# A change to a kernel

A Trainium2 kernel in raw Bass. Each change is traced through the code before it is run; then its result is given, and at the end why.

## The inputs

The reference program's inputs, by name, type and shape:

~~~text
x: float32 [32, 256, 128]
adj: float32 [256, 256]
L0_gnn_Wg0: float32 [128, 128]
L0_gnn_bg0: float32 [128]
L0_gnn_Wg1: float32 [128, 128]
L0_gnn_bg1: float32 [128]
L0_gnn_Wih: float32 [4, 512, 128]
L0_gnn_Whh: float32 [4, 512, 128]
L0_gnn_bih: float32 [4, 512]
L0_gnn_bhh: float32 [4, 512]
L1_gnn_W: float32 [128, 384]
~~~

## The kernel

This version passes the check below. Parts that the changes do not touch are left out, as marked.

~~~python
from contextlib import ExitStack
import concourse.bass as bass
from concourse import mybir
from concourse.alu_op_type import AluOpType as ALU
F32 = mybir.dt.float32
F32R = mybir.dt.float32r
BF16 = mybir.dt.bfloat16
ACT = mybir.ActivationFunctionType
AX = mybir.AxisListType
P = 128
MASKED = -1.0e30
EPS = 1e-05
def wait(eng, sem, value):
    if isinstance(value, int) and value <= 0:
        return
    eng.wait_ge(sem, value)
def graph_kernel(nc, x, adj, Wg0, bg0, Wg1, bg1, Wih, Whh, bih, bhh, Wqkv, out):
    B, T, D = x.shape
    SKIPS, G4, _ = Wih.shape
    GATES = G4 // P
    TOK = B * T
    UNIT = 512
    UNITS = TOK // UNIT
    BU = UNIT // T
    C = T // P
    CH = TOK // P
    HEADS = 4
    HD = D // HEADS
    SCALE = float(HD) ** -0.5
    assert D == P and T == 256 and GATES == 4 and SKIPS == 4
    x_v = x.rearrange("b (c p) d -> p (b c) d", p=P)
    out_v = out.rearrange("b (c p) d -> p (b c) d", p=P)
    with ExitStack() as top:
        def sb(name, shape, dt, ctx=top):
            return ctx.enter_context(nc.sbuf_tensor(name, shape, dt))
        def sem(name, ctx=top):
            return ctx.enter_context(nc.semaphore(name))
        res = sb("res", [P, CH, D], F32)
        h_hi = sb("h_hi", [P, TOK], F32R)
        h_lo = sb("h_lo", [P, TOK], F32R)
        ident = sb("ident", [P, P], F32)
# ... lines 42 to 45 left out
        head_rows = sb("head_rows", [P, HEADS], F32)
# ... lines 47 to 53 left out
        with ExitStack() as st:
# ... lines 55 to 68 left out
            bias = sb("bias", [P, SKIPS * GATES], F32, st)
# ... lines 70 to 86 left out
            bank = st.enter_context(nc.psum_tensor("bank", [P, 8, UNIT], F32))
# ... lines 88 to 131 left out
            UNITS_OF = {1: TOK // UNIT, 2: TOK // 2 // UNIT, 3: B // BATCHES4, 4: TOK // 4 // UNIT}
            WIN3 = T // 3
            N_OF = {1: UNIT, 2: UNIT, 3: BATCHES4 * WIN3, 4: UNIT}
            ITERS = {p: UNITS_OF[p] // 2 for p in UNITS_OF}
            GATES_OF = {p: 3 + 4 * (p - 1) for p in UNITS_OF}
            GATE_BASE = {p: sum(ITERS[q] * GATES_OF[q] for q in range(1, p)) for p in UNITS_OF}
            STEP_BASE = {p: sum(ITERS[q] * q for q in range(1, p)) for p in UNITS_OF}
            LATER_BASE = {p: sum(ITERS[q] * (q - 1) for q in range(1, p)) for p in UNITS_OF}
            ORDER0 = [2, 0, 3]
            ORDER = [2, 0, 1, 3]
# ... lines 142 to 153 left out
            def gates_before(p, seq, t):
                return GATE_BASE[p] + seq * GATES_OF[p] + (0 if t == 0 else 3 + 4 * (t - 1))
# ... lines 156 to 184 left out
            def _(sp):
                per = CH // len(x_loaded)
                sp.dma_start(adj_nat[:], adj.rearrange("(c p) s -> p c s", p=P)).then_inc(adj_loaded, 16)
                sp.dma_start(res[:, 0:per, :], x_v[:, 0:per, :]).then_inc(x_loaded[0], 16)
                sp.dma_start(w_nat[:, 0], Wih.rearrange("l (g r) k -> r l g k", r=P)).then_inc(wih_loaded, 16)
                sp.dma_start(w_nat[:, 1], Whh.rearrange("l (g r) k -> r l g k", r=P)).then_inc(whh_loaded, 16)
                for k in range(1, len(x_loaded)):
                    sp.dma_start(res[:, k * per:(k + 1) * per, :],
                                 x_v[:, k * per:(k + 1) * per, :]).then_inc(x_loaded[k], 16)
                sp.dma_start(wqkv[:], Wqkv).then_inc(wqkv_loaded, 16)
                sp.wait_ge(wqkv_loaded, 16)
            @block.gpsimd
            def _(pool):
                pool.memset(ident[:], 0.0).then_inc(ident_made, 1)
                pool.memset(head_rows[:], 1.0).then_inc(rows_made, 1)
                pool.wait_ge(ident_made, 1)
                pool.affine_select(out=ident[:], in_=ident[:], compare_op=ALU.not_equal, fill=1.0, base=0,
                                   pattern=[[-1, P]], channel_multiplier=1).then_inc(ident_made, 1)
                pool.wait_ge(rows_made, 1)
                pool.affine_select(out=head_rows[:], in_=head_rows[:], compare_op=ALU.is_ge, fill=0.0, base=0,
                                   pattern=[[-HD, HEADS]], channel_multiplier=1).then_inc(rows_made, 1)
                pool.wait_ge(rows_made, 2)
                pool.affine_select(out=head_rows[:], in_=head_rows[:], compare_op=ALU.is_ge, fill=0.0, base=HD - 1,
                                   pattern=[[HD, HEADS]], channel_multiplier=-1).then_inc(rows_made, 1)
                def split_x(n, slot):
                    if not there(n):
                        return
                    pool.wait_ge(s_xh, n + 1)
                    wait(pool, s_ax, n - 1)
                    pool.tensor_tensor(x_lo[:, slot], res[:, bass.ds(n * BU * C, BU * C), :],
                                       x_hi[:, slot].bitcast(F32), ALU.subtract).then_inc(s_xl, 1)
                def split_hw(n, slot):
                    if not there(n):
                        return
                    pool.wait_ge(s_hwh, n + 1)
                    wait(pool, s_h2p, n - 1)
                    pool.tensor_tensor(hw_lo[:, slot], hw[:, slot], hw_hi[:, slot].bitcast(F32),
                                       ALU.subtract).then_inc(s_hwl, 1)
                def graph_round(r, slot):
                    split_x(r + 2, slot)
                    split_hw(r, slot)
                split_x(0, 0)
                split_x(1, 1)
                graph_rounds(pool, graph_round)
                def step(p, seq, slot, t):
                    n = steps_before(p, seq, t)
                    unit = seq * 2 + slot
                    pool.wait_ge(hi_done[slot], n + 1)
                    full = cut(hid[:, slot], p)
                    if t == p - 1:
                        dst, hi = tokens(h_lo, p, unit, t), tokens(h_hi, p, unit, t)
                    else:
                        dst, hi = cut(hid_lo[:, slot], p), cut(hid_hi[:, slot], p)
                    pool.tensor_tensor(dst, full, hi.bitcast(F32), ALU.subtract).then_inc(lo_done[slot], 1)
                lstm_steps(pool, step)
# ... lines 240 to 513 left out
        with ExitStack() as st:
            hsum = sb("hsum", [P, 2, UNIT], F32, st)
            stats = sb("stats", [P, 2, BU * C, 6], F32, st)
            moments = sb("moments", [P, 2, BU * C, 2], F32, st)
            neg_mean = sb("neg_mean", [P, CH], F32, st)
            var = sb("var", [P, CH], F32, st)
            std = sb("std", [P, CH], F32, st)
            quot = sb("quot", [P, CH], F32, st)
            rstd = sb("rstd", [P, CH], F32, st)
            shift = sb("shift", [P, CH], F32, st)
            y_in = sb("y_in", [P, 2, C, D], F32, st)
            yT = sb("yT", [P, 2, T], F32, st)
            qk_hi = sb("qk_hi", [P, 2, 2 * T], F32R, st)
            qk_lo = sb("qk_lo", [P, 2, 2 * T], F32R, st)
            kp_hi = sb("kp_hi", [P, 2, HEADS, T], F32R, st)
            kp_lo = sb("kp_lo", [P, 2, HEADS, T], F32R, st)
# ... lines 530 to 537 left out
            attn = sb("attn", [P, 2, C, D], F32, st)
            bank = st.enter_context(nc.psum_tensor("bank2", [P, 8, UNIT], F32))
            SCORE_BANKS = [(0, 0), (1, 0), (0, 1), (1, 1)]
            PSUM_PT, PSUM_QKV, PSUM_O = 4, 6, 7
            s_hsum = sem("s_hsum", st)
            s_hT = sem("s_hT", st)
            s_y = sem("s_y", st)
            s_stats = sem("s_stats", st)
            s_moments = sem("s_moments", st)
            var_made = sem("var_made", st)
            std_made = sem("std_made", st)
            rstd_steps = sem("rstd_steps", st)
            normed = sem("normed", st)
            y_staged = [sem(f"y_staged{s}", st) for s in range(2)]
            s_yT = sem("s_yT", st)
            yT_made = sem("yT_made", st)
            s_qk = sem("s_qk", st)
            qk_hi_made = sem("qk_hi_made", st)
            qk_lo_made = sem("qk_lo_made", st)
            kp_made = sem("kp_made", st)
            s_v = sem("s_v", st)
            v_made = sem("v_made", st)
            s_scores = sem("s_scores", st)
# ... lines 561 to 570 left out
            attn_made = sem("attn_made", st)
            sum_made = sem("sum_made", st)
            stats2 = sem("stats2", st)
            moments2 = sem("moments2", st)
            out_written = sem("out_written", st)
            PAIR = HEADS // 2
            def batch_rounds(eng, batch_round):
                for r in range(-1, 3):
                    batch_round(r, r % 2)
                with eng.Fori(0, (B - 4) // 2) as it:
                    batch_round(it * 2 + 3, 1)
                    batch_round(it * 2 + 4, 0)
                for r in range(B - 1, B + 2):
                    batch_round(r, r % 2)
            def here(n):
                return not isinstance(n, int) or 0 <= n < B
            def wait_apart(eng, sem, value):
                eng.wait_ge(ident_made, 2)
                eng.wait_ge(sem, value)
            def norm_scales(dve, base):
                dve.wait_ge(std_made, base + 1)
                dve.reciprocal(quot[:], std[:]).then_inc(rstd_steps, 1)
                dve.wait_ge(rstd_steps, 6 * base + 1)
                dve.tensor_tensor(rstd[:], quot[:], var[:], ALU.mult).then_inc(rstd_steps, 1)
                dve.wait_ge(rstd_steps, 6 * base + 2)
                dve.tensor_tensor(quot[:], rstd[:], std[:], ALU.add).then_inc(rstd_steps, 1)
                dve.wait_ge(rstd_steps, 6 * base + 3)
                dve.reciprocal(std[:], quot[:]).then_inc(rstd_steps, 1)
                dve.wait_ge(rstd_steps, 6 * base + 4)
                dve.tensor_scalar(rstd[:], std[:], 2.0, None, ALU.mult).then_inc(rstd_steps, 1)
                dve.wait_ge(rstd_steps, 6 * base + 5)
                dve.scalar_tensor_tensor(shift[:], neg_mean[:], 1.0, rstd[:], ALU.mult,
                                         ALU.mult).then_inc(rstd_steps, 1)
            def norm_chunk(eng, chunk, done):
                ap = res[:, bass.ds(chunk, 1), :]
                eng.tensor_scalar(ap, ap, rstd[:, bass.ds(chunk, 1)], shift[:, bass.ds(chunk, 1)], ALU.mult,
                                  ALU.add).then_inc(done, 1)
            block = st.enter_context(nc.Block())
            @block.sync
            def _(sp):
                sp.wait_ge(normed, CH)
                def batch_round(r, slot):
                    if here(r + 1):
                        n = r + 1
                        wait(sp, s_yT, n - 1)
                        sp.dma_start(y_in[:, 1 - slot], res[:, bass.ds(n * C, C), :]).then_inc(y_staged[1 - slot], 16)
                batch_rounds(sp, batch_round)
                per = CH // 8
                for k in range(8):
                    sp.wait_ge(normed, CH + (k + 1) * per)
                    sp.dma_start(out_v[:, k * per:(k + 1) * per, :],
                                 res[:, k * per:(k + 1) * per, :]).then_inc(out_written, 16)
                sp.wait_ge(out_written, 16 * 8)
            @block.gpsimd
            def _(pool):
                for n in range(2):
                    pool.tensor_tensor(hsum[:, n], h_hi[:, n * UNIT:(n + 1) * UNIT].bitcast(F32),
                                       h_lo[:, n * UNIT:(n + 1) * UNIT].bitcast(F32), ALU.add).then_inc(s_hsum, 1)
                with pool.Fori(1, UNITS // 2) as it:
                    for slot in range(2):
                        n = it * 2 + slot
                        pool.wait_ge(s_hT, n - 1)
                        pool.tensor_tensor(hsum[:, slot], h_hi[:, bass.ds(n * UNIT, UNIT)].bitcast(F32),
                                           h_lo[:, bass.ds(n * UNIT, UNIT)].bitcast(F32), ALU.add).then_inc(s_hsum, 1)
                def batch_round(r, slot):
                    if here(r + 1):
                        n, nxt = r + 1, 1 - slot
                        for pair in range(2):
                            heads = slice(pair * PAIR, (pair + 1) * PAIR)
                            rows = head_rows[:, heads].unsqueeze(2).broadcast_to([P, PAIR, T])
                            for part, made, dst in ((qk_hi, qk_hi_made, kp_hi), (qk_lo, qk_lo_made, kp_lo)):
                                pool.wait_ge(made, n + 1)
                                if pair == 0:
                                    wait(pool, s_scores, (n - 1) * 4)
                                k_b = part[:, nxt, T:2 * T].bitcast(F32).unsqueeze(1).broadcast_to([P, PAIR, T])
                                pool.tensor_tensor(dst[:, nxt, heads, :], k_b, rows, ALU.mult).then_inc(kp_made, 1)
                batch_rounds(pool, batch_round)
            @block.scalar
            def _(act):
                act.wait_ge(var_made, 2 * UNITS)
                act.activation(std[:], var[:], ACT.Sqrt).then_inc(std_made, 1)
                def scores_exp(r, slot, k):
                    if here(r):
                        c, pair = SCORE_BANKS[k]
                        if k == 0:
                            wait(act, s_probT, (r - 1) * 4)
                            wait(act, inv_made, r - 1)
                        act.wait_ge(bias_ready, r * 4 + k + 1)
                        for j in range(PAIR):
                            h = pair * PAIR + j
                            col = c * HEADS + h
                            ins = act.activation(prob[:, slot, c, h, :], bank[:, k, j * T:(j + 1) * T], ACT.Exp,
                                                 bias=exp_bias[:, slot, col:col + 1], scale=SCALE,
                                                 accum_out=prob_sum[:, slot, col:col + 1])
                        ins.then_inc(exp_done, 1)
                def batch_round(r, slot):
                    nxt = 1 - slot
                    if here(r + 1):
                        act.wait_ge(s_yT, r + 2)
                        wait(act, s_v, r)
                        act.activation(yT[:, nxt], bank[:, PSUM_QKV, 0:T], ACT.Copy).then_inc(yT_made, 1)
                    scores_exp(r - 1, nxt, 3)
                    scores_exp(r, slot, 0)
                    if here(r + 1):
                        act.wait_ge(s_qk, r + 2)
                        wait(act, s_scores, r * 4)
                        wait(act, kp_made, r * 4)
                        act.activation(qk_hi[:, nxt], bank[:, PSUM_QKV, :], ACT.Copy).then_inc(qk_hi_made, 1)
                    if here(r - 1):
                        for h in range(2, HEADS):
                            act.wait_ge(s_probT, (r - 1) * 4 + h + 1)
                            wait(act, s_o, r - 1)
                            act.activation(probT[:, h].rearrange("p c t -> p (c t)"), bank[:, PSUM_PT + h % 2, :],
                                           ACT.Copy).then_inc(probT_act, 1)
                    scores_exp(r, slot, 1)
                    scores_exp(r, slot, 2)
                    if here(r):
                        act.wait_ge(s_v, r + 1)
                        wait(act, s_o, r - 1)
                        act.activation(v[:, slot].rearrange("p c d -> p (c d)"), bank[:, PSUM_QKV, 0:C * D],
                                       ACT.Copy).then_inc(v_made, 1)
                    if here(r - 1):
                        act.wait_ge(s_o, r)
                        wait(act, s_oT, r - 1)
                        act.activation(oT[:], bank[:, PSUM_O, 0:T], ACT.Copy).then_inc(oT_made, 1)
                batch_rounds(act, batch_round)
                act.wait_ge(var_made, 2 * UNITS + 2 * B)
                act.activation(std[:], var[:], ACT.Sqrt).then_inc(std_made, 1)
            @block.vector
            def _(dve):
                def keep_moments(chunk, slot, count, done):
                    dve.tensor_scalar(var[:, bass.ds(chunk, count)], moments[:, slot, 0:count, 1], EPS, None,
                                      ALU.add).then_inc(done, 1)
                    dve.tensor_scalar(neg_mean[:, bass.ds(chunk, count)], moments[:, slot, 0:count, 0], -1.0, None,
                                      ALU.mult).then_inc(done, 1)
                def residual(n, slot):
                    chunks = BU * C
                    ap = res[:, bass.ds(n * chunks, chunks), :]
                    dve.wait_ge(s_hT, n + 1)
                    dve.scalar_tensor_tensor(ap, bank[:, PSUM_PT + slot, :].rearrange("p (c d) -> p c d", d=D), 0.5,
                                             ap, ALU.mult, ALU.add).then_inc(s_y, 1)
                    wait_apart(dve, s_y, n + 1)
                    for k in range(chunks):
                        ins = dve.bn_stats(stats[:, slot, k, :], res[:, bass.ds(n * chunks + k, 1), :])
                    ins.then_inc(s_stats, 1)
                    wait_apart(dve, s_stats, n + 1)
                    for k in range(chunks):
                        ins = dve.bn_aggr(moments[:, slot, k, :], stats[:, slot, k, :])
                    ins.then_inc(s_moments, 1)
                    dve.wait_ge(s_moments, n + 1)
                    keep_moments(n * chunks, slot, chunks, var_made)
                residual(0, 0)
                residual(1, 1)
                with dve.Fori(1, UNITS // 2) as it:
                    residual(it * 2, 0)
                    residual(it * 2 + 1, 1)
                dve.wait_ge(var_made, 2 * UNITS)
                norm_scales(dve, 0)
                dve.wait_ge(rstd_steps, 6)
                with dve.Fori(0, CH // 4) as it:
                    for k in range(4):
                        norm_chunk(dve, it * 4 + k, normed)
                def row_max(r, slot, k):
                    if here(r):
                        c, pair = SCORE_BANKS[k]
                        cols = slice(c * HEADS + pair * PAIR, c * HEADS + (pair + 1) * PAIR)
                        dve.wait_ge(s_scores, r * 4 + k + 1)
                        wait(dve, exp_done, (r - 1) * 4)
                        dve.tensor_reduce(neg_max[:, slot, cols], bank[:, k, :].rearrange("p (h t) -> p h t", t=T),
                                          AX.X, ALU.max, negate=True).then_inc(max_made, 1)
                        dve.wait_ge(max_made, r * 4 + k + 1)
                        dve.tensor_scalar(exp_bias[:, slot, cols], neg_max[:, slot, cols], SCALE, None,
                                          ALU.mult).then_inc(bias_ready, 1)
                def batch_round(r, slot):
                    nxt = 1 - slot
                    if here(r - 2):
                        dve.wait_ge(exp_done, (r - 1) * 4)
                        dve.reciprocal(inv_sum[:, slot], prob_sum[:, slot]).then_inc(inv_made, 1)
                    if here(r - 1):
                        for h in range(2):
                            dve.wait_ge(s_probT, (r - 1) * 4 + h + 1)
                            wait(dve, s_o, r - 1)
                            dve.tensor_copy(probT[:, h].rearrange("p c t -> p (c t)"),
                                            bank[:, PSUM_PT + h % 2, :]).then_inc(probT_dve, 1)
                    row_max(r, slot, 0)
                    if here(r + 1):
                        dve.wait_ge(qk_hi_made, r + 2)
                        wait(dve, s_scores, r * 4)
                        wait(dve, kp_made, r * 4)
                        dve.tensor_tensor(qk_lo[:, nxt], bank[:, PSUM_QKV, :], qk_hi[:, nxt].bitcast(F32),
                                          ALU.subtract).then_inc(qk_lo_made, 1)
                    if here(r - 2):
                        n = r - 2
                        dve.wait_ge(s_oT, r - 1)
                        dve.wait_ge(inv_made, r - 1)
                        dve.tensor_tensor(attn[:, slot].rearrange("p c (h d) -> p (c h) d", d=HD),
                                          bank[:, PSUM_O, T:2 * T].rearrange("p (g d) -> p g d", d=HD),
                                          inv_sum[:, slot].unsqueeze(2).broadcast_to([P, C * HEADS, HD]),
                                          ALU.mult).then_inc(attn_made, 1)
                        dve.wait_ge(attn_made, r - 1)
                        ap = res[:, bass.ds(n * C, C), :]
                        dve.tensor_tensor(ap, ap, attn[:, slot], ALU.add).then_inc(sum_made, 1)
                    row_max(r, slot, 1)
                    if here(r - 2):
                        n = r - 2
                        wait_apart(dve, sum_made, r - 1)
                        for c in range(C):
                            ins = dve.bn_stats(stats[:, slot, c, :], res[:, bass.ds(n * C + c, 1), :])
                        ins.then_inc(stats2, 1)
                    row_max(r, slot, 2)
                    if here(r - 2):
                        wait_apart(dve, stats2, r - 1)
                        for c in range(C):
                            ins = dve.bn_aggr(moments[:, slot, c, :], stats[:, slot, c, :])
                        ins.then_inc(moments2, 1)
                    row_max(r, slot, 3)
                    if here(r - 2):
                        dve.wait_ge(moments2, r - 1)
                        keep_moments((r - 2) * C, slot, C, var_made)
                batch_rounds(dve, batch_round)
                dve.wait_ge(var_made, 2 * UNITS + 2 * B)
                norm_scales(dve, 1)
                dve.wait_ge(rstd_steps, 12)
                with dve.Fori(0, CH // 4) as it:
                    for k in range(4):
                        norm_chunk(dve, it * 4 + k, normed)
            @block.tensor
            def _(pe):
                def back_transpose(n, slot):
                    pe.wait_ge(s_hsum, n + 1)
                    wait(pe, s_y, n - 1)
                    for k in range(BU * C):
                        last = pe.transpose(bank[:, PSUM_PT + slot, k * P:(k + 1) * P],
                                            hsum[:, slot, k * P:(k + 1) * P], ident[:])
                    last.then_inc(s_hT, 1)
                back_transpose(0, 0)
                back_transpose(1, 1)
                with pe.Fori(1, UNITS // 2) as it:
                    back_transpose(it * 2, 0)
                    back_transpose(it * 2 + 1, 1)
                def scores(r, slot, k):
                    if here(r):
                        c, pair = SCORE_BANKS[k]
                        heads = slice(pair * PAIR, (pair + 1) * PAIR)
                        wait(pe, exp_done, (r - 1) * 4 + k + 1)
                        pe.matmul(bank[:, k, :], ident_bf[:], mask[:, c, :].unsqueeze(1).broadcast_to([P, PAIR, T]),
                                  start=True, stop=False)
                        pe.wait_ge(qk_lo_made, r + 1)
                        pe.wait_ge(kp_made, r * 4 + 2 * pair + 2)
                        q_hi = qk_hi[:, slot, c * P:(c + 1) * P]
                        q_lo = qk_lo[:, slot, c * P:(c + 1) * P]
                        k_hi, k_lo = (a[:, slot, heads, :].rearrange("p h t -> p (h t)") for a in (kp_hi, kp_lo))
                        pe.matmul(bank[:, k, :], q_hi, k_hi, start=False, stop=False)
                        pe.matmul(bank[:, k, :], q_hi, k_lo, start=False, stop=False)
                        pe.matmul(bank[:, k, :], q_lo, k_hi, start=False, stop=True).then_inc(s_scores, 1)
                def prob_transposes(n, slot, h):
                    if here(n):
                        if h < 2:
                            pe.wait_ge(exp_done, n * 4 + 2)
                            wait(pe, probT_act, n * 2 - 1 + h)
                        else:
                            pe.wait_ge(exp_done, n * 4 + 4)
                            pe.wait_ge(probT_dve, n * 2 + h - 1)
                        for kc in range(C):
                            for c in range(C):
                                last = pe.transpose(bank[:, PSUM_PT + h % 2, kc * T + c * P:kc * T + (c + 1) * P],
                                                    prob[:, slot, c, h, kc * P:(kc + 1) * P], ident[:])
                        last.then_inc(s_probT, 1)
                def batch_round(r, slot):
                    nxt = 1 - slot
                    if here(r + 1):
                        pe.wait_ge(y_staged[nxt], 8 * (r + 1) + (8 if nxt else 16))
                        wait(pe, qk_lo_made, r + 1)
                        wait(pe, v_made, r)
                        for c in range(C):
                            last = pe.transpose(bank[:, PSUM_QKV, c * P:(c + 1) * P], y_in[:, nxt, c, :], ident[:])
                        last.then_inc(s_yT, 1)
                    prob_transposes(r - 1, nxt, 0)
                    prob_transposes(r - 1, nxt, 1)
                    scores(r, slot, 0)
                    if here(r - 2):
                        pe.wait_ge(oT_made, r - 1)
                        for c in range(C):
                            last = pe.transpose(bank[:, PSUM_O, T + c * P:T + (c + 1) * P], oT[:, c * P:(c + 1) * P],
                                                ident[:])
                        last.then_inc(s_oT, 1)
                    if here(r + 1):
                        pe.wait_ge(yT_made, r + 2)
                        for j in range(2):
                            last = pe.matmul(bank[:, PSUM_QKV, j * T:(j + 1) * T], wqkv[:, j * D:(j + 1) * D], yT[:, nxt],
                                             start=True, stop=True)
                        last.then_inc(s_qk, 1)
                    prob_transposes(r - 1, nxt, 2)
                    prob_transposes(r - 1, nxt, 3)
                    scores(r, slot, 1)
                    scores(r, slot, 2)
                    if here(r):
                        if here(r + 1):
                            pe.wait_ge(qk_lo_made, r + 2)
                        for c in range(C):
                            last = pe.matmul(bank[:, PSUM_QKV, c * D:(c + 1) * D], yT[:, slot, c * P:(c + 1) * P],
                                             wqkv[:, 2 * D:3 * D], start=True, stop=True)
                        last.then_inc(s_v, 1)
                    if here(r - 1):
                        pe.wait_ge(probT_dve, r * 2)
                        pe.wait_ge(probT_act, r * 2)
                        pe.wait_ge(v_made, r)
                        wait(pe, attn_made, r - 1)
                        for kc in range(C):
                            for h in range(HEADS):
                                rows = slice(h * HD, (h + 1) * HD)
                                last = pe.matmul(bank[rows, PSUM_O, 0:T], v[:, nxt, kc, rows], probT[:, h, kc, :],
                                                 start=(kc == 0), stop=(kc == C - 1))
                        last.then_inc(s_o, 1)
                    scores(r, slot, 3)
                batch_rounds(pe, batch_round)
_INS = ['x', 'adj', 'L0_gnn_Wg0', 'L0_gnn_bg0', 'L0_gnn_Wg1', 'L0_gnn_bg1', 'L0_gnn_Wih', 'L0_gnn_Whh',
        'L0_gnn_bih', 'L0_gnn_bhh', 'L1_gnn_W']
_OUTS = [((32, 256, 128), 'float32')]
def kernel(**inputs):
# ... lines 891 to 896 left out
    for name in _INS:
        a = _np.ascontiguousarray(inputs[name])
        arrays[f"in_{name}_dram"] = a
        args.append(nc.dram_tensor(f"in_{name}_dram", a.shape, _mybir.dt.from_np(a.dtype), kind="ExternalInput").ap())
    for i, (shape, dtype) in enumerate(_OUTS):
        dt = _mybir.dt.from_np(_np.dtype(dtype))
        args.append(nc.dram_tensor(f"out_{i}_dram", shape, dt, kind="ExternalOutput").ap())
# ... lines 904 to 908 left out
~~~

## The check

Each version is built for the chip and then run in the instruction-level simulator with its race detector on. The run must end, and the outputs must be finite and agree with the reference within bounds. A version can fail by a data race, a semaphore race, a deadlock, NaN or inf, wrong values, a read of memory that it has not written, or a refusal by the build. The simulator fills memory that was never written with NaN and refuses most reads of bytes that still belong to an earlier tile.

## Change 1, to the kernel above

~~~diff
--- before.py
+++ after.py
@@ -512,15 +512,16 @@
                                      False, True).then_inc(pre_done[slot], 1)
                 lstm_steps(pe, step)
         with ExitStack() as st:
-            hsum = sb("hsum", [P, 2, UNIT], F32, st)
-            stats = sb("stats", [P, 2, BU * C, 6], F32, st)
-            moments = sb("moments", [P, 2, BU * C, 2], F32, st)
-            neg_mean = sb("neg_mean", [P, CH], F32, st)
-            var = sb("var", [P, CH], F32, st)
-            std = sb("std", [P, CH], F32, st)
-            quot = sb("quot", [P, CH], F32, st)
-            rstd = sb("rstd", [P, CH], F32, st)
-            shift = sb("shift", [P, CH], F32, st)
+            hsum = sb("hsum", [P, 2, T], F32, st)
+            stats = sb("stats", [P, 2, 2 * C, 6], F32, st)
+            moments = sb("moments", [P, 2, 2 * C, 2], F32, st)
+            eps_col = sb("eps_col", [P, 1], F32, st)
+            log_var = sb("log_var", [P, 2 * C], F32, st)
+            root = sb("root", [P, 2 * C], F32, st)
+            root_sq = sb("root_sq", [P, 2 * C], F32, st)
+            root_err = sb("root_err", [P, 2 * C], F32, st)
+            root_fix = sb("root_fix", [P, 2 * C], F32, st)
+            rstd = sb("rstd", [P, 2, 2 * C], F32, st)
             y_in = sb("y_in", [P, 2, C, D], F32, st)
             yT = sb("yT", [P, 2, T], F32, st)
             qk_hi = sb("qk_hi", [P, 2, 2 * T], F32R, st)
@@ -542,12 +543,21 @@
             s_hsum = sem("s_hsum", st)
             s_hT = sem("s_hT", st)
             s_y = sem("s_y", st)
-            s_stats = sem("s_stats", st)
-            s_moments = sem("s_moments", st)
-            var_made = sem("var_made", st)
-            std_made = sem("std_made", st)
-            rstd_steps = sem("rstd_steps", st)
-            normed = sem("normed", st)
+            y_stats = sem("y_stats", st)
+            y_normed = sem("y_normed", st)
+            sum_made = sem("sum_made", st)
+            sum_stats = sem("sum_stats", st)
+            out_centred = sem("out_centred", st)
+            out_normed = sem("out_normed", st)
+            out_written = sem("out_written", st)
+            eps_set = sem("eps_set", st)
+            moments_made = sem("moments_made", st)
+            log_made = sem("log_made", st)
+            root_made = sem("root_made", st)
+            root_sq_made = sem("root_sq_made", st)
+            root_err_made = sem("root_err_made", st)
+            root_fix_made = sem("root_fix_made", st)
+            rstd_made = sem("rstd_made", st)
             y_staged = [sem(f"y_staged{s}", st) for s in range(2)]
             s_yT = sem("s_yT", st)
             yT_made = sem("yT_made", st)
@@ -569,86 +579,86 @@
             s_oT = sem("s_oT", st)
             inv_made = sem("inv_made", st)
             attn_made = sem("attn_made", st)
-            sum_made = sem("sum_made", st)
-            stats2 = sem("stats2", st)
-            moments2 = sem("moments2", st)
-            out_written = sem("out_written", st)
             PAIR = HEADS // 2
+            LEAD = 4
+            LAG = 3
             def batch_rounds(eng, batch_round):
-                for r in range(-1, 3):
+                for r in range(-LEAD, LAG + 2):
                     batch_round(r, r % 2)
-                with eng.Fori(0, (B - 4) // 2) as it:
-                    batch_round(it * 2 + 3, 1)
-                    batch_round(it * 2 + 4, 0)
-                for r in range(B - 1, B + 2):
+                with eng.Fori(0, (B - LEAD - LAG - 3) // 2) as it:
+                    batch_round(it * 2 + LAG + 2, 1)
+                    batch_round(it * 2 + LAG + 3, 0)
+                for r in range(B - LEAD - 1, B + LAG):
                     batch_round(r, r % 2)
             def here(n):
                 return not isinstance(n, int) or 0 <= n < B
-            def wait_apart(eng, sem, value):
+            def wait_apart(eng, *pairs):
                 eng.wait_ge(ident_made, 2)
-                eng.wait_ge(sem, value)
-            def norm_scales(dve, base):
-                dve.wait_ge(std_made, base + 1)
-                dve.reciprocal(quot[:], std[:]).then_inc(rstd_steps, 1)
-                dve.wait_ge(rstd_steps, 6 * base + 1)
-                dve.tensor_tensor(rstd[:], quot[:], var[:], ALU.mult).then_inc(rstd_steps, 1)
-                dve.wait_ge(rstd_steps, 6 * base + 2)
-                dve.tensor_tensor(quot[:], rstd[:], std[:], ALU.add).then_inc(rstd_steps, 1)
-                dve.wait_ge(rstd_steps, 6 * base + 3)
-                dve.reciprocal(std[:], quot[:]).then_inc(rstd_steps, 1)
-                dve.wait_ge(rstd_steps, 6 * base + 4)
-                dve.tensor_scalar(rstd[:], std[:], 2.0, None, ALU.mult).then_inc(rstd_steps, 1)
-                dve.wait_ge(rstd_steps, 6 * base + 5)
-                dve.scalar_tensor_tensor(shift[:], neg_mean[:], 1.0, rstd[:], ALU.mult,
-                                         ALU.mult).then_inc(rstd_steps, 1)
-            def norm_chunk(eng, chunk, done):
-                ap = res[:, bass.ds(chunk, 1), :]
-                eng.tensor_scalar(ap, ap, rstd[:, bass.ds(chunk, 1)], shift[:, bass.ds(chunk, 1)], ALU.mult,
-                                  ALU.add).then_inc(done, 1)
+                for semaphore, value in pairs:
+                    wait(eng, semaphore, value)
+            def tokens_of(n):
+                return res[:, bass.ds(n * C, C), :]
+            def scales_in(r):
+                return not isinstance(r, int) or r > -LEAD
+            def scale_columns(r):
+                return slice(0 if here(r + LEAD - 1) else C, 2 * C if here(r - LAG) else C)
+            def scale_round(r):
+                return r + LEAD
             block = st.enter_context(nc.Block())
             @block.sync
             def _(sp):
-                sp.wait_ge(normed, CH)
                 def batch_round(r, slot):
-                    if here(r + 1):
-                        n = r + 1
-                        wait(sp, s_yT, n - 1)
-                        sp.dma_start(y_in[:, 1 - slot], res[:, bass.ds(n * C, C), :]).then_inc(y_staged[1 - slot], 16)
+                    if here(r + LEAD - 1):
+                        n = r + LEAD - 1
+                        if isinstance(r, int):
+                            wait(sp, s_yT, n - 1)
+                        sp.wait_ge(y_normed, n + 1)
+                        sp.dma_start(y_in[:, 1 - slot], tokens_of(n)).then_inc(y_staged[1 - slot], 16)
+                    if here(r - LAG):
+                        n = r - LAG
+                        sp.wait_ge(out_normed, n + 1)
+                        sp.dma_start(out_v[:, bass.ds(n * C, C), :], tokens_of(n)).then_inc(out_written, 16)
                 batch_rounds(sp, batch_round)
-                per = CH // 8
-                for k in range(8):
-                    sp.wait_ge(normed, CH + (k + 1) * per)
-                    sp.dma_start(out_v[:, k * per:(k + 1) * per, :],
-                                 res[:, k * per:(k + 1) * per, :]).then_inc(out_written, 16)
-                sp.wait_ge(out_written, 16 * 8)
+                sp.wait_ge(out_written, 16 * B)
             @block.gpsimd
             def _(pool):
-                for n in range(2):
-                    pool.tensor_tensor(hsum[:, n], h_hi[:, n * UNIT:(n + 1) * UNIT].bitcast(F32),
-                                       h_lo[:, n * UNIT:(n + 1) * UNIT].bitcast(F32), ALU.add).then_inc(s_hsum, 1)
-                with pool.Fori(1, UNITS // 2) as it:
-                    for slot in range(2):
-                        n = it * 2 + slot
-                        pool.wait_ge(s_hT, n - 1)
-                        pool.tensor_tensor(hsum[:, slot], h_hi[:, bass.ds(n * UNIT, UNIT)].bitcast(F32),
-                                           h_lo[:, bass.ds(n * UNIT, UNIT)].bitcast(F32), ALU.add).then_inc(s_hsum, 1)
+                pool.memset(eps_col[:], EPS).then_inc(eps_set, 1)
+                def head_keys(n, slot, pair):
+                    heads = slice(pair * PAIR, (pair + 1) * PAIR)
+                    rows = head_rows[:, heads].unsqueeze(2).broadcast_to([P, PAIR, T])
+                    for part, made, dst in ((qk_hi, qk_hi_made, kp_hi), (qk_lo, qk_lo_made, kp_lo)):
+                        pool.wait_ge(made, n + 1)
+                        if pair == 0:
+                            wait(pool, s_scores, (n - 1) * 4)
+                        k_b = part[:, slot, T:2 * T].bitcast(F32).unsqueeze(1).broadcast_to([P, PAIR, T])
+                        pool.tensor_tensor(dst[:, slot, heads, :], k_b, rows, ALU.mult).then_inc(kp_made, 1)
                 def batch_round(r, slot):
+                    nxt = 1 - slot
+                    if here(r + LEAD):
+                        n = r + LEAD
+                        wait_apart(pool, (s_hT, n - 1))
+                        pool.tensor_tensor(hsum[:, slot], h_hi[:, bass.ds(n * T, T)].bitcast(F32),
+                                           h_lo[:, bass.ds(n * T, T)].bitcast(F32), ALU.add).then_inc(s_hsum, 1)
                     if here(r + 1):
-                        n, nxt = r + 1, 1 - slot
-                        for pair in range(2):
-                            heads = slice(pair * PAIR, (pair + 1) * PAIR)
-                            rows = head_rows[:, heads].unsqueeze(2).broadcast_to([P, PAIR, T])
-                            for part, made, dst in ((qk_hi, qk_hi_made, kp_hi), (qk_lo, qk_lo_made, kp_lo)):
-                                pool.wait_ge(made, n + 1)
-                                if pair == 0:
-                                    wait(pool, s_scores, (n - 1) * 4)
-                                k_b = part[:, nxt, T:2 * T].bitcast(F32).unsqueeze(1).broadcast_to([P, PAIR, T])
-                                pool.tensor_tensor(dst[:, nxt, heads, :], k_b, rows, ALU.mult).then_inc(kp_made, 1)
+                        head_keys(r + 1, nxt, 0)
+                    if here(r - 2):
+                        n = r - 2
+                        wait_apart(pool, (attn_made, n + 1))
+                        pool.tensor_tensor(tokens_of(n), tokens_of(n), attn[:, slot], ALU.add).then_inc(sum_made, 1)
+                    if here(r + 1):
+                        head_keys(r + 1, nxt, 1)
+                    if here(r - LAG):
+                        n = r - LAG
+                        mean = moments[:, nxt, C:2 * C, 0].unsqueeze(2).broadcast_to([P, C, D])
+                        scale = rstd[:, slot, C:2 * C].unsqueeze(2).broadcast_to([P, C, D])
+                        wait_apart(pool, (moments_made, scale_round(r)))
+                        pool.tensor_tensor(tokens_of(n), tokens_of(n), mean, ALU.subtract).then_inc(out_centred, 1)
+                        wait_apart(pool, (out_centred, n + 1), (rstd_made, scale_round(r)))
+                        pool.tensor_tensor(tokens_of(n), tokens_of(n), scale, ALU.mult).then_inc(out_normed, 1)
                 batch_rounds(pool, batch_round)
             @block.scalar
             def _(act):
-                act.wait_ge(var_made, 2 * UNITS)
-                act.activation(std[:], var[:], ACT.Sqrt).then_inc(std_made, 1)
+                act.wait_ge(eps_set, 1)
                 def scores_exp(r, slot, k):
                     if here(r):
                         c, pair = SCORE_BANKS[k]
@@ -670,66 +680,41 @@
                         wait(act, s_v, r)
                         act.activation(yT[:, nxt], bank[:, PSUM_QKV, 0:T], ACT.Copy).then_inc(yT_made, 1)
                     scores_exp(r - 1, nxt, 3)
-                    scores_exp(r, slot, 0)
                     if here(r + 1):
                         act.wait_ge(s_qk, r + 2)
                         wait(act, s_scores, r * 4)
                         wait(act, kp_made, r * 4)
                         act.activation(qk_hi[:, nxt], bank[:, PSUM_QKV, :], ACT.Copy).then_inc(qk_hi_made, 1)
+                    scores_exp(r, slot, 0)
                     if here(r - 1):
                         for h in range(2, HEADS):
                             act.wait_ge(s_probT, (r - 1) * 4 + h + 1)
                             wait(act, s_o, r - 1)
                             act.activation(probT[:, h].rearrange("p c t -> p (c t)"), bank[:, PSUM_PT + h % 2, :],
                                            ACT.Copy).then_inc(probT_act, 1)
-                    scores_exp(r, slot, 1)
-                    scores_exp(r, slot, 2)
                     if here(r):
                         act.wait_ge(s_v, r + 1)
                         wait(act, s_o, r - 1)
                         act.activation(v[:, slot].rearrange("p c d -> p (c d)"), bank[:, PSUM_QKV, 0:C * D],
                                        ACT.Copy).then_inc(v_made, 1)
+                    if scales_in(r):
+                        k, cols = scale_round(r), scale_columns(r)
+                        act.wait_ge(moments_made, k)
+                        wait(act, root_made, k - 1)
+                        act.activation(log_var[:, cols], moments[:, nxt, cols, 1], ACT.Ln,
+                                       bias=eps_col[:]).then_inc(log_made, 1)
+                        act.wait_ge(log_made, k)
+                        wait(act, rstd_made, k - 1)
+                        act.activation(root[:, cols], log_var[:, cols], ACT.Exp, scale=-0.5).then_inc(root_made, 1)
+                    scores_exp(r, slot, 1)
+                    scores_exp(r, slot, 2)
                     if here(r - 1):
                         act.wait_ge(s_o, r)
                         wait(act, s_oT, r - 1)
                         act.activation(oT[:], bank[:, PSUM_O, 0:T], ACT.Copy).then_inc(oT_made, 1)
                 batch_rounds(act, batch_round)
-                act.wait_ge(var_made, 2 * UNITS + 2 * B)
-                act.activation(std[:], var[:], ACT.Sqrt).then_inc(std_made, 1)
             @block.vector
             def _(dve):
-                def keep_moments(chunk, slot, count, done):
-                    dve.tensor_scalar(var[:, bass.ds(chunk, count)], moments[:, slot, 0:count, 1], EPS, None,
-                                      ALU.add).then_inc(done, 1)
-                    dve.tensor_scalar(neg_mean[:, bass.ds(chunk, count)], moments[:, slot, 0:count, 0], -1.0, None,
-                                      ALU.mult).then_inc(done, 1)
-                def residual(n, slot):
-                    chunks = BU * C
-                    ap = res[:, bass.ds(n * chunks, chunks), :]
-                    dve.wait_ge(s_hT, n + 1)
-                    dve.scalar_tensor_tensor(ap, bank[:, PSUM_PT + slot, :].rearrange("p (c d) -> p c d", d=D), 0.5,
-                                             ap, ALU.mult, ALU.add).then_inc(s_y, 1)
-                    wait_apart(dve, s_y, n + 1)
-                    for k in range(chunks):
-                        ins = dve.bn_stats(stats[:, slot, k, :], res[:, bass.ds(n * chunks + k, 1), :])
-                    ins.then_inc(s_stats, 1)
-                    wait_apart(dve, s_stats, n + 1)
-                    for k in range(chunks):
-                        ins = dve.bn_aggr(moments[:, slot, k, :], stats[:, slot, k, :])
-                    ins.then_inc(s_moments, 1)
-                    dve.wait_ge(s_moments, n + 1)
-                    keep_moments(n * chunks, slot, chunks, var_made)
-                residual(0, 0)
-                residual(1, 1)
-                with dve.Fori(1, UNITS // 2) as it:
-                    residual(it * 2, 0)
-                    residual(it * 2 + 1, 1)
-                dve.wait_ge(var_made, 2 * UNITS)
-                norm_scales(dve, 0)
-                dve.wait_ge(rstd_steps, 6)
-                with dve.Fori(0, CH // 4) as it:
-                    for k in range(4):
-                        norm_chunk(dve, it * 4 + k, normed)
                 def row_max(r, slot, k):
                     if here(r):
                         c, pair = SCORE_BANKS[k]
@@ -760,54 +745,75 @@
                         dve.tensor_tensor(qk_lo[:, nxt], bank[:, PSUM_QKV, :], qk_hi[:, nxt].bitcast(F32),
                                           ALU.subtract).then_inc(qk_lo_made, 1)
                     if here(r - 2):
-                        n = r - 2
                         dve.wait_ge(s_oT, r - 1)
                         dve.wait_ge(inv_made, r - 1)
+                        wait(dve, sum_made, r - 3)
                         dve.tensor_tensor(attn[:, slot].rearrange("p c (h d) -> p (c h) d", d=HD),
                                           bank[:, PSUM_O, T:2 * T].rearrange("p (g d) -> p g d", d=HD),
                                           inv_sum[:, slot].unsqueeze(2).broadcast_to([P, C * HEADS, HD]),
                                           ALU.mult).then_inc(attn_made, 1)
-                        dve.wait_ge(attn_made, r - 1)
-                        ap = res[:, bass.ds(n * C, C), :]
-                        dve.tensor_tensor(ap, ap, attn[:, slot], ALU.add).then_inc(sum_made, 1)
                     row_max(r, slot, 1)
+                    if scales_in(r):
+                        k, cols = scale_round(r), scale_columns(r)
+                        dve.wait_ge(root_made, k)
+                        dve.tensor_tensor(root_sq[:, cols], root[:, cols], root[:, cols],
+                                          ALU.mult).then_inc(root_sq_made, 1)
+                    row_max(r, slot, 2)
+                    if scales_in(r):
+                        dve.wait_ge(root_sq_made, k)
+                        dve.scalar_tensor_tensor(root_err[:, cols], moments[:, nxt, cols, 1], EPS, root_sq[:, cols],
+                                                 ALU.add, ALU.mult).then_inc(root_err_made, 1)
+                    if here(r + LEAD):
+                        n = r + LEAD
+                        dve.wait_ge(s_hT, n + 1)
+                        if here(r):
+                            dve.wait_ge(v_made, r + 1)
+                        dve.scalar_tensor_tensor(tokens_of(n), bank[:, PSUM_QKV, T:2 * T].rearrange(
+                            "p (c d) -> p c d", d=D), 0.5, tokens_of(n), ALU.mult, ALU.add).then_inc(s_y, 1)
+                    if scales_in(r):
+                        dve.wait_ge(root_err_made, k)
+                        dve.tensor_scalar(root_fix[:, cols], root_err[:, cols], -0.5, 1.5, ALU.mult,
+                                          ALU.add).then_inc(root_fix_made, 1)
+                    row_max(r, slot, 3)
+                    if scales_in(r):
+                        dve.wait_ge(root_fix_made, k)
+                        wait(dve, out_normed, r - LAG - 1)
+                        dve.tensor_tensor(rstd[:, slot, cols], root_fix[:, cols], root[:, cols],
+                                          ALU.mult).then_inc(rstd_made, 1)
+                    if here(r + LEAD):
+                        n = r + LEAD
+                        wait_apart(dve, (s_y, n + 1))
+                        for c in range(C):
+                            ins = dve.bn_stats(stats[:, slot, c, :], res[:, bass.ds(n * C + c, 1), :])
+                        ins.then_inc(y_stats, 1)
+                    if here(r + LEAD - 1):
+                        n = r + LEAD - 1
+                        wait_apart(dve, (rstd_made, scale_round(r)))
+                        for c in range(C):
+                            ap = res[:, bass.ds(n * C + c, 1), :]
+                            ins = dve.tensor_scalar(ap, ap, moments[:, nxt, c, 0:1], rstd[:, slot, c:c + 1],
+                                                    ALU.subtract, ALU.mult)
+                        ins.then_inc(y_normed, 1)
                     if here(r - 2):
                         n = r - 2
-                        wait_apart(dve, sum_made, r - 1)
+                        wait_apart(dve, (sum_made, n + 1))
                         for c in range(C):
-                            ins = dve.bn_stats(stats[:, slot, c, :], res[:, bass.ds(n * C + c, 1), :])
-                        ins.then_inc(stats2, 1)
-                    row_max(r, slot, 2)
-                    if here(r - 2):
-                        wait_apart(dve, stats2, r - 1)
-                        for c in range(C):
+                            ins = dve.bn_stats(stats[:, slot, C + c, :], res[:, bass.ds(n * C + c, 1), :])
+                        ins.then_inc(sum_stats, 1)
+                    if here(r + LEAD) or here(r - 2):
+                        waits = []
+                        if here(r + LEAD):
+                            waits.append((y_stats, r + LEAD + 1))
+                        if here(r - 2):
+                            waits.append((sum_stats, r - 1))
+                        wait_apart(dve, *waits, (out_centred, r - LAG))
+                        cols = range(0 if here(r + LEAD) else C, 2 * C if here(r - 2) else C)
+                        for c in cols:
                             ins = dve.bn_aggr(moments[:, slot, c, :], stats[:, slot, c, :])
-                        ins.then_inc(moments2, 1)
-                    row_max(r, slot, 3)
-                    if here(r - 2):
-                        dve.wait_ge(moments2, r - 1)
-                        keep_moments((r - 2) * C, slot, C, var_made)
+                        ins.then_inc(moments_made, 1)
                 batch_rounds(dve, batch_round)
-                dve.wait_ge(var_made, 2 * UNITS + 2 * B)
-                norm_scales(dve, 1)
-                dve.wait_ge(rstd_steps, 12)
-                with dve.Fori(0, CH // 4) as it:
-                    for k in range(4):
-                        norm_chunk(dve, it * 4 + k, normed)
             @block.tensor
             def _(pe):
-                def back_transpose(n, slot):
-                    pe.wait_ge(s_hsum, n + 1)
-                    wait(pe, s_y, n - 1)
-                    for k in range(BU * C):
-                        last = pe.transpose(bank[:, PSUM_PT + slot, k * P:(k + 1) * P],
-                                            hsum[:, slot, k * P:(k + 1) * P], ident[:])
-                    last.then_inc(s_hT, 1)
-                back_transpose(0, 0)
-                back_transpose(1, 1)
-                with pe.Fori(1, UNITS // 2) as it:
-                    back_transpose(it * 2, 0)
-                    back_transpose(it * 2 + 1, 1)
                 def scores(r, slot, k):
                     if here(r):
                         c, pair = SCORE_BANKS[k]
@@ -842,6 +848,8 @@
                         pe.wait_ge(y_staged[nxt], 8 * (r + 1) + (8 if nxt else 16))
                         wait(pe, qk_lo_made, r + 1)
                         wait(pe, v_made, r)
+                        if here(r + LEAD - 1):
+                            wait(pe, s_y, r + LEAD)
                         for c in range(C):
                             last = pe.transpose(bank[:, PSUM_QKV, c * P:(c + 1) * P], y_in[:, nxt, c, :], ident[:])
                         last.then_inc(s_yT, 1)
@@ -863,14 +871,23 @@
                     prob_transposes(r - 1, nxt, 2)
                     prob_transposes(r - 1, nxt, 3)
                     scores(r, slot, 1)
-                    scores(r, slot, 2)
+                    if here(r + 1):
+                        pe.wait_ge(qk_lo_made, r + 2)
+                    if here(r + LEAD):
+                        n = r + LEAD
+                        pe.wait_ge(s_hsum, n + 1)
+                        if isinstance(r, int) and r <= 0:
+                            wait(pe, s_y, n)
+                        for c in range(C):
+                            last = pe.transpose(bank[:, PSUM_QKV, T + c * P:T + (c + 1) * P],
+                                                hsum[:, slot, c * P:(c + 1) * P], ident[:])
+                        last.then_inc(s_hT, 1)
                     if here(r):
-                        if here(r + 1):
-                            pe.wait_ge(qk_lo_made, r + 2)
                         for c in range(C):
                             last = pe.matmul(bank[:, PSUM_QKV, c * D:(c + 1) * D], yT[:, slot, c * P:(c + 1) * P],
                                              wqkv[:, 2 * D:3 * D], start=True, stop=True)
                         last.then_inc(s_v, 1)
+                    scores(r, slot, 2)
                     if here(r - 1):
                         pe.wait_ge(probT_dve, r * 2)
                         pe.wait_ge(probT_act, r * 2)
~~~

### Trace

1. The hunks, in order.
   - Buffers: `hsum` goes to T columns per slot; `stats`, `moments` get 2C = 4 columns per slot. `var`, `std`, `quot`, `shift`, `neg_mean` go. `eps_col`, `log_var`, `root*` are new, and `rstd` gets two slots.
   - Semaphores: 13 names new, 8 gone, `sum_made` and `out_written` moved.
   - `batch_rounds`: rounds -4..34. Helpers `tokens_of`, `scales_in`, `scale_columns`, `scale_round` are new.
   - sync: `y_in` loads three rounds ahead of the current batch, output stores three behind.
   - gpsimd: `eps_col`, per-batch `hsum`, split head keys, the sum, centring and scaling of the output.
   - scalar: `Sqrt` goes; `Ln` and `Exp` per round; `scores_exp(r, slot, 0)` goes after `qk_hi`, and `v` before exps 1 and 2.
   - vector: residual, Newton step, both norms per round.
   - tensor: back transposes go from banks 4 and 5 to bank 6, columns T:2T; `scores` 2 goes after `v`.

2. Loop bounds. Static `range(-4, 5)`, then 22//2 = 11 trips: r = 5,6 up to 25,26, then `range(27, 35)`. No round is missed, and slots match r % 2. Inside the loop r+4 is at most 30 and r-3 at least 2, so `here` returning True for expressions is right. SBUF shrinks, as `hsum` alone drops 2 KiB per partition.

3. Bank 6 is the crowded place. Per round: PE writes y (0:T), ACT copies `yT`, PE writes q/k (all), ACT reads `qk_hi`, DVE reads `qk_lo`, PE writes hT (T:2T), PE writes v (0:T), ACT reads v, DVE reads T:2T. Can ACT and DVE read together, which the Trainium skill's PSUM page calls a collision? `if here(r): dve.wait_ge(v_made, r + 1)` puts the residual after ACT's v copy. PE's v writes are before that copy too.

4. Does PE overwrite T:2T before the residual has read it? At r = -3 the back transpose waits `s_y` >= 1; at r = -1 the y transposes wait `s_y` >= r+4 = 3, and the later back transpose has the same bound. At r = 5, `wait(pe, s_y, r + LEAD)` asks for 9, batches 0..8, all those transposed by round 4. At r = 28 it asks for 32, the last. From 29 on nothing writes hT. Before hT, `pe.wait_ge(qk_lo_made, r + 2)` follows both q/k reads. The next y transposes wait `v_made` >= r. These waits hold.

5. Round 31 has no `here(32)`, so v of 31 has no direct wait for v of 30. `prob_transposes(30, .., 2)` waits `exp_done` >= 124, the exp that ACT issues after that v copy; the Trainium skill states strict FIFO for ScalarE. This order is closed by that wait.

6. v matmuls use start=True in the bank that holds hT. The PSUM page says that only bits are cleared, not data, and nothing accumulates onto hT. The data stays.

7. `hsum`: batch n uses slot n % 2; Pool waits `s_hT` >= n-1, so batch n-2 has been transposed. For n = 0, 1 the value is at most 0 and is skipped rightly. PE waits `s_hsum` >= n+1.

8. `y_in`: batch n = r+3 goes to slot 1-slot, the parity of n. PE asks 8n+16 for even n, 8n+8 for odd n: 16 per load of that slot, so 16, 16, 32, 32. In the loop the `s_yT` wait is absent: can the load overwrite a batch that PE still reads? `sp.wait_ge(y_normed, n + 1)` follows DVE's round r, in which DVE waited `qk_hi_made` >= r+2; ACT had waited `s_yT` >= r+2 = n-1. The transposes of n-2 are finished, transitively.

9. Moments. Round r ends with `moments_made` = r+5. Round r waits r+4 and reads slot nxt, the previous round's. Columns: r = -3..2 give 0:2, r = 3..28 give 0:4, r = 29..34 give 2:4. The writers at round r-1 use `here(r+3)` and `here(r-3)`: the same test, so nothing unwritten is read. At r = 34, k = 38, and rounds -4..33 make 38 increments.

10. Overwriting moments: Pool reads means of n = r-3 from nxt in round r; DVE rewrites that slot at the end of r+1 after `out_centred` >= r-2 = n+1. ACT's read is behind `root_made`, on which DVE waited.

11. The scale chain. `log_var` is rewritten after `root_made` >= k-1. `root` is rewritten after `rstd_made` >= k-1, DVE's last read. Each DVE step waits for its predecessor's semaphore, which matters since the Vector engine page says the drain does not make same-engine reads safe. `rstd[slot]` waits `out_normed` >= r-4, the Pool reader of two rounds ago. `k` and `cols` are still the scale values when used; `cols = range(...)` comes later.

12. `eps_col`: Pool's memset increments `eps_set`, and ACT waits for it first. `Exp` without a bias takes the form that the passing `Sqrt` took. Pool touches only SBUF operands; the residual has one PSUM input. The new operands suit their engines.

13. `res` batch n: residual, `s_y`, statistics, norm at the next round after `rstd_made`, load to `y_in`, then Pool's sum after `attn_made`. That sum is ordered after the load through `y_staged`, PE and the attention chain. Pool centres after `moments_made`, which covers the second statistics; scaling waits `out_centred`; the store waits `out_normed`. `attn[slot]` is rewritten after `sum_made` >= r-3. Ordered throughout.

14. Deadlock, middle round r = 10. PE needs `qk_lo_made` 12 before hT: DVE gives it after `row_max(10,0)`, whose scores PE issued earlier, and after `qk_hi`, which ACT now does before exp(10,0). Scores 2 need `kp_made` 44, from Pool round 9 after the sum of batch 7, whose attention DVE made in round 9. PE's o waits `attn_made` 9, which DVE makes before `row_max(10,1)`. ACT's v waits for PE's v, issued before scores 2. Then `Ln` waits `moments_made` 14, DVE's end of round 9. DVE waits `root_made` after `row_max(10,1)`, so ACT is not held by exp(10,1). DVE's `sum_made` 9 comes from Pool after pair 0 of batch 11, with `qk_lo` already done. No cycle.

15. Start: r = -1 needs `y_staged[0]` >= 16. The load is in sync's round -3 after `y_normed` >= 1, made in DVE's round -3 from `moments_made` 1. End: 32 stores, `out_written` 512, waited on only as the full total. Neither end stalls.

16. Values: root = (var+eps)^-0.5, then root·(1.5 - 0.5·(var+eps)·root²), a Newton step; the norm is (x - mean)·rstd. Batch n reads h columns n·T and chunks n·C, consistent with the old 512-token unit.

17. No fault was found. The riskiest new access is DVE's residual read of bank 6 beside ACT's v copy and PE's next writes; `dve.wait_ge(v_made, r + 1)` and `wait(pe, s_y, r + LEAD)` close it. What remains is unseen lines and numerical tolerance. The forecast is a pass.

Verdict before the run: it passes the check (chance of passing: 88 in 100).

### Result

The version passed the check.

## Why change 1 passed

A near version deadlocked:

~~~text
DeadlockException: Deadlock detected!
simulate(): machine quiescent with 9 timeline(s) still parked — deadlock:
  The program has branches, so an instruction said to be still to come may never run.
  Core 0: PE is stuck at I-5667 (Matmult, kernel.py:853): s_y (Sem163) is 32 and must be >= 33. Everything found on this core that adds to it has run; DVE I-4565 (TensorScalarPtr, kernel.py:771) is the last in program order.
  Core 0: DVE is stuck at I-4657 (EventSemaphore, just before kernel.py:738): s_probT (Sem193) is 112 and must be >= 113. PE I-5674 (Matmult, kernel.py:842) would add 1, but comes 6 instructions after I-5667, where PE is stuck; 15 more instructions would add to it.
[cut]
~~~

From that version to this one:

~~~diff
--- before.py
+++ after.py
@@ -849,5 +849,6 @@
                         wait(pe, qk_lo_made, r + 1)
                         wait(pe, v_made, r)
-                        wait(pe, s_y, r + LEAD)
+                        if here(r + LEAD - 1):
+                            wait(pe, s_y, r + LEAD)
                         for c in range(C):
                             last = pe.transpose(bank[:, PSUM_QKV, c * P:(c + 1) * P], y_in[:, nxt, c, :], ident[:])
~~~

The place that could most easily have broken is the end of the `s_y` count in PE's y transposes. DVE adds to `s_y` once per batch, under `if here(r + LEAD)`, so it reaches 32 in round 27 and never more. PE still has y transposes to issue in rounds 29 and 30, because `here(r + 1)` stays true. There `r + LEAD` is 33 and 34.

The line `if here(r + LEAD - 1):` drops the wait in those two rounds. Round 28 still waits for 32, so the last residual read of `bank[:, PSUM_QKV, T:2 * T]` is done before PE writes that bank again. Rounds 29 and 30 have no residual left to wait for.

The near version lacks only that guard. Its message shows PE stuck with `s_y` 32 where 33 is needed, which is round 29, and DVE waiting for `s_probT` 113 = 28·4 + 1, which PE would give later in the same round.

The deciding rule comes from the code, and the message confirms it: a wait may not ask for more increments than the program makes. The wait matters on the chip because the PSUM page says that two engines in one bank and quadrant collide. The ordering claims themselves were not run on a chip.

The trace in hindsight. Step 4 decided it: it follows `wait(pe, s_y, r + LEAD)` to 32 at r = 28 and finds that no hT is written from round 29 on (the q/k matmuls still write those columns in rounds 29 and 30). It does not name the guard that keeps rounds 29 and 30 from asking for 33 and 34, and step 15's end check covers only `out_written`; the near version fills that gap. The other recounted values hold: 11 loop trips, 38 `moments_made` increments, `exp_done` 124, `kp_made` 44. The pass settles the doubts of step 17 about unseen lines and tolerance for the checker, not for a chip.

To carry over. When a pipelined loop waits on a stage that runs several rounds ahead, compare the wait's value in the last drained rounds with the total number of increments, and check that the guard removing the wait leaves the final read covered by an earlier round.
